# A change to a kernel

A Trainium2 kernel in raw Bass. Each change is traced through the code before it is run; then its result is given, and at the end why.

## The inputs

From the reference program:

~~~python
kernel_name = 'mk_adaln_d1_jaxref_r8_0bcd7a'
~~~

The reference program's inputs, by name, type and shape:

~~~text
L0_attn_x: float32 [2, 1024, 256]
L0_attn_W_qkvz: float32 [12288, 256]
L0_attn_W_ba: float32 [64, 256]
L0_attn_conv_w: float32 [8192, 4]
L0_attn_dt_bias: float32 [32]
L0_attn_A_log: float32 [32]
L0_attn_norm_w: float32 [128]
L0_attn_W_out: float32 [256, 4096]
L0_ffn_gate_weight: float32 [8, 256]
L0_ffn_gate_up_weights: float32 [8, 352, 256]
L0_ffn_down_weights: float32 [8, 256, 176]
L0_ffn_shared_gate_up: float32 [704, 256]
L0_ffn_shared_down: float32 [256, 352]
L0_c: float32 [2, 256]
L0_wmod: float32 [256, 1536]
~~~

## The kernel

This version passes the check below. Parts that the changes do not touch are left out, as marked.

~~~python
from contextlib import ExitStack
import numpy as np
import concourse.bass as bass
from concourse import mybir
F32 = mybir.dt.float32
F16 = mybir.dt.float16
BF16 = mybir.dt.bfloat16
ALU = mybir.AluOpType
ACT = mybir.ActivationFunctionType
AX_X = mybir.AxisListType.X
P = 128
BATCH, SEQ, DM = 2, 1024, 256
TOK = BATCH * SEQ
KT = DM // P
HQK, RATIO, HD = 16, 2, 128
HV = HQK * RATIO
CH = 128
NCH = SEQ // CH
UNITS = NCH * RATIO
GU = 8
NG = UNITS // GU
HALVES = HQK * BATCH
TAPS = 4
EPS_LN, EPS_RMS = 1e-5, 1e-6
C_T, C_X = 64.0, 4096.0
BS = 16
# ... lines 27 to 33 left out
NE, FE, FS = 8, 176, 352
PARTS = 3
FALL = NE * FE + FS
# ... lines 37 to 42 stand in the diff
ORDER = {
# ... lines 44 to 61 left out
def half_order(engine):
    return [tuple(int(part) if part.isdigit() else part for part in word.split(".")) for word in ORDER[engine].split()]
STAGE_B = {"Ba", "Bb", "Bc", "Be", "Z", "O", "Y"}
# ... lines 65 to 67 left out
class Half:
    def __init__(self, r, b, a=True, bb=True):
        self.r, self.b, self.a, self.bb = r, b, a, bb
# ... lines 71 to 73 left out
        self.fill = {f: i for i, f in enumerate(fills)}
# ... lines 75 to 81 stand in the diff
        return self.r * (2 * per) + (self.b * per + k)
    def before(self):
        return self.r * 2 + (self.b + 1)
    def loads_a(self, per):
        return self.r * per + ((self.b + 1) // 2 + 1) * per
# ... lines 87 to 102 left out
def build(nc, d_x, d_wqkv, d_wz, d_wo, d_conv, d_wba, d_dt, d_alog, d_norm, d_c, d_wmod,
          d_gate, d_wg, d_wu, d_wd, d_cst, d_lmask, d_ipat, d_expert, d_lower, out):
    rows_dram = nc.dram_tensor("gate_rows", (HALVES, UNITS * CH), F32).ap()
    cols_dram = nc.dram_tensor("gate_columns", (HALVES, P, 2, UNITS), F32).ap()
    n_dram = nc.dram_tensor("n_rows", (UNITS, P + 1, P), F32).ap()
    t_dram = nc.dram_tensor("block_inverses", (2, 2, UNITS, NB_, BS, BS), F16).ap()
    with ExitStack() as keep:
        def sb(name, shape, dt=F32, ctx=keep):
            return ctx.enter_context(nc.sbuf_tensor(name, shape, dt))
        def sem(name):
            return keep.enter_context(nc.semaphore(name))
        hT = sb("hT", [P, KT, TOK])
        accT = sb("accT", [P, KT, TOK])
# ... lines 116 to 193 stand in the diff
        s_eA = sem("exp_a_log")
# ... lines 195 to 200 left out
        s_rowsd = sem("rows_stored")
        with ExitStack() as c1:
            xT = sb("xT1", [P, KT, TOK], ctx=c1)
            xc = sb("xc1", [P, KT, TOK], ctx=c1)
            xsq = sb("xsq1", [P, KT, TOK], ctx=c1)
            diag = sb("diag1", [P, TOK], ctx=c1)
            small = sb("small1", [P, 2, TOK // P], ctx=c1)
            cT = sb("cT", [P, KT, BATCH], ctx=c1)
            scT = sb("scT", [P, KT, BATCH], ctx=c1)
            wmod = sb("wmod", [P, KT, 6 * DM], ctx=c1)
            wba = sb("wba", [P, KT, 2 * HV], ctx=c1)
# ... lines 212 to 214 left out
            NT = TOK // P
# ... lines 216 to 218 left out
            zz = sb("zz", [P, NT, HV], ctx=c1)
            z2 = sb("z2", [P, NT, HV], ctx=c1)
            pl = sb("pl", [P, NT, HV], ctx=c1)
# ... lines 222 to 229 stand in the diff
            pack_v = colpack[:].rearrange("p z (k b) (c h) -> p b z c k h", b=BATCH, h=RATIO)
# ... lines 231 to 241 stand in the diff
                sp.dma_start(rows_dram.rearrange("n (u t) -> (n u) t", t=CH).rearrange("(q p) t -> p q t", p=P),
                             rows[:]).then_inc(s_rowsd, 16)
# ... lines 244 to 265 stand in the diff
                                              start=(kt == 0), stop=(kt == KT - 1))
                mm.then_inc(s_ba, 1)
# ... lines 268 to 272 left out
                for q in range(4):
                    nc.tensor.transpose(psA[:, q, 0:P],
                                        colpack[:, 0, q * 8:(q + 1) * 8, :].rearrange("p n u -> p (n u)"), ident).then_inc(s_rows, 1)
            @block.scalar
# ... lines 277 to 284 stand in the diff
                for b in range(BATCH):
                    ps = psA[:, b, :].rearrange("p (c y k h) -> p c y k h", c=NCH, y=2, h=RATIO)
                    nc.scalar.activation(pack_v[:, b, 1], ps[:, :, 0], ACT.Sigmoid).then_inc(s_beta, 1)
            @block.gpsimd
            def _(pool):
                nc.gpsimd.memset(neghalf[:], -0.5).then_inc(s_half, 1)
# ... lines 291 to 316 stand in the diff
                    ins.then_inc(s_chain, 1)
                    dve.wait_ge(s_chain, count[0])
                a_ps = psA[:, 0:2, :].rearrange("p b (c y h) -> p (b c) y h", c=NCH, y=2)[:, :, 1, :]
                wide = lambda t: t[:].unsqueeze(1).to_broadcast([P, NT, HV])
# ... lines 321 to 342 left out
                for q in range(4):
                    dve.wait_ge(s_rows, q + 1)
                    nc.vector.tensor_copy(rows[:, q, :], psA[:, q, 0:P]).then_inc(s_rowsv, 1)
        s_init = sem("constants_set")
        s_mask = sem("masks_loaded")
# ... lines 348 to 353 stand in the diff
        free = [sem(f"bank{i}_free") for i in range(2)]
# ... lines 355 to 402 left out
        with ExitStack() as c2:
            def sb2(name, shape, dt=F32):
                return sb(name, shape, dt, ctx=c2)
# ... lines 406 to 408 left out
            TT = [sb2(f"TT{i}", [P, UNITS, P]) for i in range(2)]
            att = [sb2(f"att{i}", [P, UNITS, P]) for i in range(2)]
            Tw = sb2("Tw", [P, UNITS, P])
# ... lines 412 to 421 stand in the diff
            causal = sb2("causal", [P, P])
# ... lines 423 to 460 left out
            def ps2(name):
                return c2.enter_context(nc.psum_tensor(name, [P, BLK], F32))
# ... lines 463 to 482 left out
            def _(sp):
# ... lines 484 to 487 left out
                def blocks_step(h):
# ... lines 489 to 500 left out
                    for y_, (t, stored, landed) in enumerate(((T16, s_tst, s_t16), (TT16, s_ttst, s_tt16))):
# ... lines 502 to 504 left out
                        for k in range(NB_):
                            at = slice(k * BS, (k + 1) * BS)
                            sp.dma_start(t[at].rearrange("r z u i -> r (z u) i")[:, :, at],
                                         t_dram[y_, :, :, k].rearrange("z u r c -> r (z u) c")).then_inc(landed, 16)
# ... lines 509 to 523 stand in the diff
                        for e in ("pe", "act", "dve", "pool"):
                            sp.wait_ge(half_done[e], r * 2 + (b + 1))
                        sp.dma_start(wq[b][:], d_wqkv[bass.ds(r + 1, 1)].rearrange("a p k n -> p (a k) n")
                                     ).then_inc(ld_w[b], 16)
# ... lines 528 to 534 stand in the diff
                        sp.dma_start(wo[1 - b][:], d_wo[bass.ds(kz, 1)].rearrange("a p k n -> p (a k) n")
# ... lines 536 to 542 stand in the diff
                    sp.wait_ge(half_done[e], HALVES - 1)
# ... lines 544 to 549 stand in the diff
                def fill(h, f):
# ... lines 551 to 554 left out
                def step(h, s):
                    kind, a, b = s[0], h.pa, h.pb
# ... lines 557 to 563 stand in the diff
                            at = a * SEQ + hf * BLK
                            for kt in range(KT):
                                last = mm(ps[:], wq[a][:, kt, co:co + HD], hT[:, kt, at:at + BLK],
# ... lines 567 to 713 left out
            def _(act):
# ... lines 715 to 717 left out
                def step(h, s):
                    kind, a, b = s[0], h.pa, h.pb
                    if kind == "P":
                        i = TILES.index(s[1])
# ... lines 722 to 728 stand in the diff
                        if i == 2 and h.later:
                            act.wait_ge(s_ttf, h.A(2, 0))
                        for hf in range(2):
                            ps, done = content(h, (*s, hf))
                            at = TAPS - 1 + hf * BLK
                            nc.scalar.activation(raw[i % 2][:, at:at + BLK], ps[:], ACT.Copy).then_inc(done, 1)
                    elif kind == "conv":
# ... lines 736 to 738 left out
                        nc.scalar.activation(t, t, ACT.Silu).then_inc(s_silu2, 1)
                        if i == 1:
                            if h.later:
                                act.wait_ge(half_done["pe"], h.before())
                            act.wait_ge(s_silu2, h.A(4, 2))
# ... lines 744 to 750 stand in the diff
                        nc.scalar.activation(eg[a][:], col[a][:, 0, :], ACT.Exp).then_inc(s_exp, 1)
                    elif kind == "decay":
# ... lines 753 to 756 left out
                    elif kind == "R":
                        ps, done = content(h, s)
                        if h.later:
                            act.wait_ge(half_done["pe"], h.before())
# ... lines 761 to 860 left out
            def _(dve):
# ... lines 862 to 867 left out
                def step(h, s):
                    kind, a, b = s[0], h.pa, h.pb
                    if kind == "conv":
                        i = TILES.index(s[1])
                        for hf in range(2):
                            written(h, ("P", s[1], hf))
# ... lines 874 to 880 stand in the diff
                            dve.wait_ge(s_ttf, h.A(2, 0))
                        v.tensor_scalar(t, raw[i % 2][:, TAPS - 1:TAPS - 1 + SEQ], w[:, TAPS - 1:TAPS], None,
                                        ALU.mult).then_inc(s_conv, 1)
                        for j in range(1, TAPS):
                            dve.wait_ge(s_conv, h.A(16, 4 * i + j))
                            k = TAPS - 1 - j
                            v.scalar_tensor_tensor(t, raw[i % 2][:, k:k + SEQ], w[:, k:k + 1], t, ALU.mult,
                                                   ALU.add).then_inc(s_conv, 1)
                    elif kind == "S":
                        dve.wait_ge(s_qsum, h.A(1, 1))
                        v.tensor_scalar(msq[:], tx[0][:, 0:NCH], 1.0 / HD, EPS_RMS, ALU.mult,
                                        ALU.add).then_inc(s_msq, 1)
# ... lines 893 to 1079 left out
            def _(pool):
                g_ = nc.gpsimd
                def step(h, s):
# ... lines 1083 to 1094 left out
                    elif kind == "KK":
                        pool.wait_ge(s_nh, h.A(4, s[1] + 1))
                        us = slice(4 * s[1], 4 * s[1] + 4)
                        g_.tensor_tensor(N16[:, 1, us, :], gb[:, us, :], N16[:, 0, us, :],
                                         ALU.subtract).then_inc(s_nl, 1)
                    elif kind == "zero":
                        if s[1] == 0:
                            if h.later:
                                pool.wait_ge(half_done["pe"], h.before())
                                pool.wait_ge(half_done["dve"], h.before())
                            t = Tw[:].rearrange("p u i -> p (u i)")
# ... lines 1106 to 1112 stand in the diff
                        g = s[1]
                        pool.wait_ge(s_conv, h.A(16, 16))
                        waited_alone(pool)
                        g_.tensor_copy(XF[g], ipat[:, 0, :].unsqueeze(1).to_broadcast([P, GU, 64])).then_inc(s_xi, 1)
# ... lines 1117 to 1155 left out
                constants(pool)
# ... lines 1157 to 1163 stand in the diff
        s_rt = sem("router_steps")
        s_re = sem("router_exp")
# ... lines 1166 to 1171 stand in the diff
        s_y3 = sem("block_products")
        s_out = sem("block_done")
# ... lines 1174 to 1180 stand in the diff
            small = sb("small3", [P, 2, TOK // P], ctx=c3)
            wgate = sb("wgate", [P, KT, NE], ctx=c3)
            wg = sb("wg", [P, KT, FT * P], ctx=c3)
            wu = sb("wu", [P, KT, FT * P], ctx=c3)
            wd = sb("wd", [P, FT, DM], ctx=c3)
            expert = sb("expert", [PARTS * (NE + 1), FT * P], ctx=c3)
            expert16 = sb("expert16", [PARTS * (NE + 1), FT * P], BF16, ctx=c3)
            lower = sb("lower", [P, NE, NE], ctx=c3)
            lg = sb("lg", [P, NT, NE], ctx=c3)
            mx = sb("mx", [P, NT], ctx=c3)
            sm = sb("sm", [P, NT], ctx=c3)
            pr = sb("pr", [P, NT, NE], ctx=c3)
            gt = sb("gt", [P, NT, NE, NE], ctx=c3)
# ... lines 1194 to 1200 stand in the diff
            sg = [sb(f"sg{i}", [P, BLK], ctx=c3) for i in range(2)]
            gm = [sb(f"gm{i}", [P, BLK], ctx=c3) for i in range(2)]
            hid = [sb(f"hid{i}", [P, BLK], ctx=c3) for i in range(2)]
            psA = c3.enter_context(nc.psum_tensor("psA3", [P, 4, BLK], F32))
            psB = c3.enter_context(nc.psum_tensor("psB3", [P, 4, BLK], F32))
# ... lines 1206 to 1292 stand in the diff
                def step(ins):
                    count[0] += 1
# ... lines 1295 to 1301 stand in the diff
                step(v.tensor_reduce(sm[:], pr[:], AX_X, ALU.add))
                step(v.reciprocal(sm[:], sm[:]))
# ... lines 1304 to 1313 left out
                for z in range(PARTS):
                    step(v.tensor_copy(part16[:], comb[:]))
# ... lines 1316 to 1342 stand in the diff
    import concourse.bacc as bacc
# ... lines 1344 to 1349 left out
    wba = np.asarray(L0_attn_W_ba).reshape(HQK, 2, RATIO, DM).transpose(1, 0, 2, 3).reshape(2 * HV, DM)
    conv = np.asarray(L0_attn_conv_w)
# ... lines 1352 to 1356 left out
    down = np.asarray(L0_ffn_down_weights).transpose(0, 2, 1).reshape(NE * FE, DM)
# ... lines 1358 to 1370 left out
    earlier = np.broadcast_to(np.arange(NE)[None, :] < np.arange(NE)[:, None], (P, NE, NE)).astype(np.float32)
# ... lines 1372 to 1390 left out
~~~

## The check

Each version is built for the chip and then run in the instruction-level simulator with its race detector on. The run must end, and the outputs must be finite and agree with the reference within bounds. A version can fail by a data race, a semaphore race, a deadlock, NaN or inf, wrong values, a read of memory that it has not written, or a refusal by the build. The simulator fills memory that was never written with NaN and refuses most reads of bytes that still belong to an earlier tile.

## Change 1, to the kernel above

~~~diff
--- before.py
+++ after.py
@@ -37,6 +37,7 @@
 FT = -(-FALL // P)
 BLK = 512
 NBLK = TOK // BLK
+LN_T = TOK // P // BATCH
 FAR = -1.0e30
 TILES = ["k", "q", "v0", "v1"]
 TILE_COL = {"q": 0, "k": 1, "v0": 2, "v1": 3}
@@ -75,7 +76,12 @@
         self.per_bank = sum(len(bank_fills(s)) for s in half_order("pe")) // 2
         self.bank_base = sum(len(bank_fills(s)) for s in half_order("pe") if s[0] not in STAGE_B) // 2
     def steps(self, engine):
-        return [s for s in half_order(engine) if (self.bb if s[0] in STAGE_B else self.a)]
+        found = [s for s in half_order(engine) if (self.bb if s[0] in STAGE_B else self.a)]
+        if not self.bb and engine in ("act", "dve"):
+            first = [s for s in found if s[0] not in ("gates", "decay")]
+            at = first.index(("conv", "q")) + 1
+            return first[:at] + [s for s in found if s[0] in ("gates", "decay")] + first[at:]
+        return found
     def A(self, per, k):
         return self.r * (2 * per) + ((self.b + 1) * per + k)
     def B(self, per, k):
@@ -116,78 +122,93 @@
         mod = sb("mod", [P, 6, KT, BATCH])
         ident = sb("identity", [P, P])[:]
         neghalf = sb("neghalf", [P, RATIO])
+        means = sb("means", [P, P])[:]
+        stash = sb("stash", [P, KT, TOK])
         def layernorm_sems(tag):
             return {k: sem(f"{tag}_{k}") for k in
                     ("mean", "xc", "sq", "var", "ve", "sd", "newton", "diag", "wide", "xn", "h")}
-        def ln_pe(pe, s, mean_w, src, xc_sq, diag, ps_mean, ps_var):
+        def ln_pe(pe, s, mean_w, src, xc_sq, diag, ps_mean, ps_var, ready, products=None):
             for n in range(NBLK):
+                ready(n)
                 for kt in range(KT):
                     mm = nc.tensor.matmul(ps_mean[:, n, :], mean_w, src[:, kt, n * BLK:(n + 1) * BLK],
                                           start=(kt == 0), stop=(kt == KT - 1))
                 mm.then_inc(s["mean"], 1)
+            for g in range(BATCH):
+                pe.wait_ge(s["sq"], (g + 1) * NBLK // BATCH)
+                for t in range(g * LN_T, (g + 1) * LN_T):
+                    for kt in range(KT):
+                        mm = nc.tensor.matmul(ps_var[:, g, t:t + 1], xc_sq[:, kt, t * P:(t + 1) * P], mean_w[:, 0:1],
+                                              start=(kt == 0), stop=(kt == KT - 1))
+                mm.then_inc(s["var"], 1)
+            if products:
+                products()
             for n in range(NBLK):
-                pe.wait_ge(s["sq"], n + 1)
-                for t in range(n * BLK // P, (n + 1) * BLK // P):
-                    for kt in range(KT):
-                        mm = nc.tensor.matmul(ps_var[:, 0, t:t + 1], xc_sq[:, kt, t * P:(t + 1) * P], mean_w[:, 0:1],
-                                              start=(kt == 0), stop=(kt == KT - 1))
-            mm.then_inc(s["var"], 1)
-            for n in range(NBLK):
-                pe.wait_ge(s["diag"], n + 1)
+                pe.wait_ge(s["diag"], n // (NBLK // BATCH) + 1)
                 nc.tensor.matmul(ps_mean[:, n, :], mean_w, diag[:, n * BLK:(n + 1) * BLK], start=True,
                                  stop=True).then_inc(s["wide"], 1)
-        def ln_act(act, s, xc, xc_sq, small):
+        def ln_act(act, s, xc, xc_sq, small, shift):
             for n in range(NBLK):
                 act.wait_ge(s["xc"], n + 1)
                 nc.scalar.activation(xc_sq[:, :, n * BLK:(n + 1) * BLK], xc[:, :, n * BLK:(n + 1) * BLK],
                                      ACT.Square).then_inc(s["sq"], 1)
-            act.wait_ge(s["ve"], 1)
-            nc.scalar.activation(small[:, 1], small[:, 0], ACT.Sqrt).then_inc(s["sd"], 1)
-        def ln_dve(dve, s, src, xc, diag, small, ps_mean, ps_var, shift, scale):
+            for g in range(BATCH):
+                act.wait_ge(s["ve"], g + 1)
+                at = slice(g * LN_T, (g + 1) * LN_T)
+                nc.scalar.activation(small[:, 1, at], small[:, 0, at], ACT.Sqrt).then_inc(s["sd"], 1)
             for n in range(NBLK):
-                dve.wait_ge(s["mean"], n + 1)
-                nc.vector.tensor_tensor(xc[:, :, n * BLK:(n + 1) * BLK], src[:, :, n * BLK:(n + 1) * BLK],
-                                        ps_mean[:, n, :].unsqueeze(1).to_broadcast([P, KT, BLK]),
-                                        ALU.subtract).then_inc(s["xc"], 1)
-            ve, sd = small[:, 0], small[:, 1]
-            dve.wait_ge(s["var"], 1)
-            nc.vector.tensor_scalar(ve, ps_var[:, 0, 0:TOK // P], EPS_LN, None, ALU.add).then_inc(s["ve"], 1)
-            dve.wait_ge(s["sd"], 1)
-            nc.vector.reciprocal(sd, sd).then_inc(s["newton"], 1)
-            dve.wait_ge(s["newton"], 1)
-            nc.vector.tensor_tensor(ve, ve, sd, ALU.mult).then_inc(s["newton"], 1)
-            dve.wait_ge(s["newton"], 2)
-            nc.vector.tensor_tensor(ve, ve, sd, ALU.mult).then_inc(s["newton"], 1)
-            dve.wait_ge(s["newton"], 3)
-            nc.vector.tensor_scalar(ve, ve, -0.5, 1.5, ALU.mult, ALU.add).then_inc(s["newton"], 1)
-            dve.wait_ge(s["newton"], 4)
-            nc.vector.tensor_tensor(sd, ve, sd, ALU.mult).then_inc(s["newton"], 1)
-            dve.wait_ge(s["newton"], 5)
-            for t in range(TOK // P):
-                ins = nc.vector.tensor_scalar(diag[:, t * P:(t + 1) * P], ident, small[:, 1, t:t + 1], None, ALU.mult)
-                if t % (BLK // P) == BLK // P - 1:
-                    ins.then_inc(s["diag"], 1)
+                b = n // (NBLK // BATCH)
+                for kt in range(KT):
+                    act.wait_ge(s["xn"], KT * n + kt + 1)
+                    nc.scalar.activation(hT[:, kt, n * BLK:(n + 1) * BLK], xc[:, kt, n * BLK:(n + 1) * BLK],
+                                         ACT.Identity, bias=mod[:, shift, kt, b:b + 1]).then_inc(s["h"], 1)
+        def ln_centre(dve, s, n, src, xc, ps_mean):
+            dve.wait_ge(s["mean"], n + 1)
+            nc.vector.tensor_tensor(xc[:, :, n * BLK:(n + 1) * BLK], src[:, :, n * BLK:(n + 1) * BLK],
+                                    ps_mean[:, n, :].unsqueeze(1).to_broadcast([P, KT, BLK]),
+                                    ALU.subtract).then_inc(s["xc"], 1)
+        def ln_dve(dve, s, xc, diag, small, ps_mean, ps_var, scale, between=None):
+            for g in range(BATCH):
+                at = slice(g * LN_T, (g + 1) * LN_T)
+                ve, sd = small[:, 0, at], small[:, 1, at]
+                dve.wait_ge(s["var"], g + 1)
+                nc.vector.tensor_scalar(ve, ps_var[:, g, at], EPS_LN, None, ALU.add).then_inc(s["ve"], 1)
+                dve.wait_ge(s["sd"], g + 1)
+                nc.vector.reciprocal(sd, sd).then_inc(s["newton"], 1)
+                dve.wait_ge(s["newton"], 5 * g + 1)
+                nc.vector.tensor_tensor(ve, ve, sd, ALU.mult).then_inc(s["newton"], 1)
+                dve.wait_ge(s["newton"], 5 * g + 2)
+                nc.vector.tensor_tensor(ve, ve, sd, ALU.mult).then_inc(s["newton"], 1)
+                dve.wait_ge(s["newton"], 5 * g + 3)
+                nc.vector.tensor_scalar(ve, ve, -0.5, 1.5, ALU.mult, ALU.add).then_inc(s["newton"], 1)
+                dve.wait_ge(s["newton"], 5 * g + 4)
+                nc.vector.tensor_tensor(sd, ve, sd, ALU.mult).then_inc(s["newton"], 1)
+                dve.wait_ge(s["newton"], 5 * g + 5)
+                for t in range(g * LN_T, (g + 1) * LN_T):
+                    ins = nc.vector.tensor_scalar(diag[:, t * P:(t + 1) * P], ident, small[:, 1, t:t + 1], float(DM),
+                                                  ALU.mult, ALU.mult)
+                ins.then_inc(s["diag"], 1)
+            if between:
+                between()
             for n in range(NBLK):
+                b = n // (NBLK // BATCH)
                 dve.wait_ge(s["wide"], n + 1)
-                nc.vector.scalar_tensor_tensor(xc[:, :, n * BLK:(n + 1) * BLK], xc[:, :, n * BLK:(n + 1) * BLK],
-                                               float(DM), ps_mean[:, n, :].unsqueeze(1).to_broadcast([P, KT, BLK]),
-                                               ALU.mult, ALU.mult).then_inc(s["xn"], 1)
-            dve.wait_ge(s["xn"], NBLK)
-            for kt in range(KT):
-                for b in range(BATCH):
-                    nc.vector.tensor_scalar(hT[:, kt, b * SEQ:(b + 1) * SEQ], xc[:, kt, b * SEQ:(b + 1) * SEQ],
-                                            mod[:, scale, kt, b:b + 1], mod[:, shift, kt, b:b + 1],
-                                            ALU.mult, ALU.add).then_inc(s["h"], 1)
+                for kt in range(KT):
+                    t = xc[:, kt, n * BLK:(n + 1) * BLK]
+                    nc.vector.scalar_tensor_tensor(t, t, mod[:, scale, kt, b:b + 1], ps_mean[:, n, :],
+                                                   ALU.mult, ALU.mult).then_inc(s["xn"], 1)
         mid = keep.enter_context(ExitStack())
         normw = sb("normw", [P, 1], ctx=mid)
         s_load = sem("prepare_loads")
         s_loadc = sem("modulation_loads")
-        s_loadx = sem("x_loads")
+        s_loadm = sem("means_loaded")
+        s_loadi = sem("identity_loaded")
+        s_loadx = [sem(f"x_block{n}_loaded") for n in range(NBLK)]
+        s_ldx3 = sem("x_reloaded")
         s_ln = layernorm_sems("ln1")
         s_half = sem("neghalf_set")
         s_silu = sem("silu_c")
         s_mod = sem("mod_products")
-        s_modv = sem("mod_done")
         s_ba = sem("ba_products")
         s_chain = sem("gate_steps")
         s_link = sem("prepare_steps")
@@ -222,8 +243,7 @@
             gg = sb("gg", [P, NT, HV], ctx=c1)
             rows = sb("rows", [P, 4, P], ctx=c1)
             colpack = sb("colpack", [P, 2, HALVES, UNITS], ctx=c1)
-            cst1 = sb("cst1", [P, 2, P], ctx=c1)
-            tri, means = cst1[:, 0, :], cst1[:, 1, :]
+            tri = sb("tri", [P, P], ctx=c1)[:]
             gneg = sb("gneg", [P, 2, KT, BATCH], ctx=c1)
             psA = c1.enter_context(nc.psum_tensor("psA1", [P, 4, BLK], F32))
             psB = c1.enter_context(nc.psum_tensor("psB1", [P, 4, BLK], F32))
@@ -231,11 +251,14 @@
             block = c1.enter_context(nc.Block())
             @block.sync
             def _(sp):
+                sp.dma_start(means, d_cst[:, 3]).then_inc(s_loadm, 16)
+                for n in range(NBLK):
+                    at = slice(n * BLK, (n + 1) * BLK)
+                    sp.dma_start(xT[:, :, at], d_x[:, :, at]).then_inc(s_loadx[n], 16)
+                sp.dma_start(ident, d_cst[:, 0]).then_inc(s_loadi, 16)
                 for dst, src in ((cT[:], d_c), (wmod[:], d_wmod)):
                     sp.dma_start(dst, src).then_inc(s_loadc, 16)
-                for dst, src in ((cst1[:], d_cst[:, 2:4]), (ident, d_cst[:, 0]), (xT[:], d_x)):
-                    sp.dma_start(dst, src).then_inc(s_loadx, 16)
-                for dst, src in ((wba[:], d_wba), (dt[:], d_dt.partition_broadcast(P)),
+                for dst, src in ((tri, d_cst[:, 2]), (wba[:], d_wba), (dt[:], d_dt.partition_broadcast(P)),
                                  (alog[:], d_alog.partition_broadcast(P)), (normw[:], d_norm)):
                     sp.dma_start(dst, src).then_inc(s_load, 16)
                 sp.wait_ge(s_rowsv, 4)
@@ -244,22 +267,27 @@
                 sp.wait_ge(s_beta, 2)
                 for z in range(2):
                     sp.dma_start(cols_dram[:, :, z, :].rearrange("n p u -> p n u"), colpack[:, z]).then_inc(s_rowsd, 16)
-                sp.wait_ge(s_rowsd, 48)
             @block.tensor
             def _(pe):
-                pe.wait_ge(s_loadc, 32)
-                pe.wait_ge(s_silu, 1)
-                for m in range(6 * KT):
-                    for kt in range(KT):
-                        mm = nc.tensor.matmul(psB[:, 0, m * BATCH:(m + 1) * BATCH], wmod[:, kt, m * P:(m + 1) * P],
-                                              scT[:, kt, :], start=(kt == 0), stop=(kt == KT - 1))
-                mm.then_inc(s_mod, 1)
-                pe.wait_ge(s_modv, 1)
-                pe.wait_ge(s_loadx, 48)
-                ln_pe(pe, s_ln, means, xT, xsq, diag, psA, psB)
-                pe.wait_ge(s_ln["h"], KT * BATCH)
-                pe.wait_ge(s_load, 64)
+                def modulation():
+                    pe.wait_ge(s_loadc, 32)
+                    pe.wait_ge(s_silu, 1)
+                    for m in range(6 * KT):
+                        for kt in range(KT):
+                            mm = nc.tensor.matmul(psB[:, 2, m * BATCH:(m + 1) * BATCH], wmod[:, kt, m * P:(m + 1) * P],
+                                                  scT[:, kt, :], start=(kt == 0), stop=(kt == KT - 1))
+                    mm.then_inc(s_mod, 1)
+                def ready(n):
+                    if n == 0:
+                        pe.wait_ge(s_loadm, 16)
+                    pe.wait_ge(s_loadx[n], 16)
+                ln_pe(pe, s_ln, means, xT, xsq, diag, psA, psB, ready, modulation)
+                pe.wait_ge(s_load, 80)
+                pe.wait_ge(s_ln["wide"], NBLK)
                 for t in range(NT):
+                    if t % (BLK // P) == 0:
+                        pe.wait_ge(s_ln["xn"], KT * NBLK // BATCH * (t // LN_T + 1))
+                        pe.wait_ge(s_ln["h"], KT * (t * P // BLK + 1))
                     for kt in range(KT):
                         mm = nc.tensor.matmul(psA[:, t // 8, (t % 8) * 64:(t % 8) * 64 + 2 * HV],
                                               hT[:, kt, t * P:(t + 1) * P], wba[:, kt, :],
@@ -277,8 +305,8 @@
             def _(act):
                 act.wait_ge(s_loadc, 32)
                 nc.scalar.activation(scT[:], cT[:], ACT.Silu).then_inc(s_silu, 1)
-                ln_act(act, s_ln, xc, xsq, small)
-                act.wait_ge(s_load, 64)
+                ln_act(act, s_ln, xc, xsq, small, 0)
+                act.wait_ge(s_load, 80)
                 nc.scalar.activation(eA[:], alog[:], ACT.Exp).then_inc(s_eA, 1)
                 act.wait_ge(s_chain, 3)
                 nc.scalar.activation(uu[:], ab[:], ACT.Exp, scale=-1.0).then_inc(s_u, 1)
@@ -291,26 +319,28 @@
                 nc.gpsimd.memset(accT[:], 0.0).then_inc(s_half, 1)
             @block.vector
             def _(dve):
-                dve.wait_ge(s_mod, 1)
                 steps = [0]
                 def link(ins):
                     steps[0] += 1
                     ins.then_inc(s_link, 1)
                     dve.wait_ge(s_link, steps[0])
-                link(nc.vector.tensor_copy(mod[:].rearrange("p m k b -> p (m k b)"), psB[:, 0, 0:6 * KT * BATCH]))
-                for m in (1, 4):
-                    link(nc.vector.tensor_scalar(mod[:, m], mod[:, m], 1.0, None, ALU.add))
-                for i, m in enumerate((2, 5)):
-                    link(nc.vector.tensor_scalar(gneg[:, 0], mod[:, m], -1.0, None, ALU.mult))
-                    link(nc.vector.tensor_tensor(gneg[:, 1], mod[:, m], gneg[:, 0], ALU.max))
-                    link(nc.vector.tensor_scalar(gneg[:, 0], mod[:, m], 0.0, 2.0, ALU.is_ge, ALU.mult))
-                    link(nc.vector.tensor_scalar(gneg[:, 0], gneg[:, 0], -1.0, None, ALU.add))
-                    link(nc.vector.scalar_tensor_tensor(mod[:, m], gneg[:, 1], 0.25, gneg[:, 0], ALU.max, ALU.mult))
-                nc.vector.memset(gneg[:, 0], 0.0).then_inc(s_modv, 1)
-                dve.wait_ge(s_loadx, 48)
-                ln_dve(dve, s_ln, xT, xc, diag, small, psA, psB, 0, 1)
+                def modulation():
+                    dve.wait_ge(s_mod, 1)
+                    link(nc.vector.tensor_copy(mod[:].rearrange("p m k b -> p (m k b)"), psB[:, 2, 0:6 * KT * BATCH]))
+                    for m in (1, 4):
+                        link(nc.vector.tensor_scalar(mod[:, m], mod[:, m], 1.0, None, ALU.add))
+                    for i, m in enumerate((2, 5)):
+                        link(nc.vector.tensor_scalar(gneg[:, 0], mod[:, m], -1.0, None, ALU.mult))
+                        link(nc.vector.tensor_tensor(gneg[:, 1], mod[:, m], gneg[:, 0], ALU.max))
+                        link(nc.vector.tensor_scalar(gneg[:, 0], mod[:, m], 0.0, 2.0, ALU.is_ge, ALU.mult))
+                        link(nc.vector.tensor_scalar(gneg[:, 0], gneg[:, 0], -1.0, None, ALU.add))
+                        link(nc.vector.scalar_tensor_tensor(mod[:, m], gneg[:, 1], 0.25, gneg[:, 0], ALU.max, ALU.mult))
+                for n in range(NBLK):
+                    ln_centre(dve, s_ln, n, xT, xc, psA)
+                dve.wait_ge(s_loadi, 16)
+                ln_dve(dve, s_ln, xc, diag, small, psA, psB, 1, modulation)
                 dve.wait_ge(s_ba, 1)
-                dve.wait_ge(s_load, 64)
+                dve.wait_ge(s_load, 80)
                 count = [0]
                 def step(ins):
                     count[0] += 1
@@ -348,6 +378,7 @@
         s_alone = sem("waits_alone")
         half_done = {e: sem(f"half_done_{e}") for e in ("pe", "act", "dve", "pool")}
         ld_w = [sem(f"weights_loaded{i}") for i in range(2)]
+        ld_col = [sem(f"columns_loaded{i}") for i in range(2)]
         ld_zo = [sem(f"zo_loaded{i}") for i in range(2)]
         ld_gb = sem("rows_loaded")
         full = [sem(f"bank{i}_full") for i in range(2)]
@@ -412,10 +443,10 @@
             T16 = Tw[:].bitcast(F16).rearrange("p u i -> p (u i)").rearrange("p (z u i) -> p z u i", z=2, i=P)
             N16 = sb2("N16", [P, 2, UNITS, P], F16)
             XI = [sb2(f"XI{i}", [P, 2, GU, P], F16) for i in range(LV)]
-            gb = sb2("gb", [P, UNITS, P])
+            gb = stash[:, 0].rearrange("p (u i) -> p u i", i=P)
             raw = [sb2(f"raw{i}", [P, TAPS - 1 + SEQ]) for i in range(2)]
-            vT = sb2("vT", [P, RATIO, SEQ])
-            TT16 = vT[:].bitcast(F16).rearrange("p r (u i) -> p r u i", i=P)
+            vT = stash[:, 1].rearrange("p (r n) -> p r n", r=RATIO)
+            TT16 = vT.bitcast(F16).rearrange("p r (u i) -> p r u i", i=P)
             XF = [raw[g][:, 4:4 + GU * 64].rearrange("p (u i) -> p u i", u=GU) for g in range(NG)]
             sqr = [N16[:, g].bitcast(F32).rearrange("p u i -> p (u i)") for g in range(2)]
             NB = sb2("NB", [P, BS * BS])
@@ -509,15 +540,17 @@
                 for kh, b in ((0, 0), (0, 1)):
                     sp.dma_start(wq[b][:], d_wqkv[kh]).then_inc(ld_w[b], 16)
                     sp.dma_start(cw[b][:], d_conv[kh]).then_inc(ld_w[b], 16)
-                    sp.dma_start(col[b][:], cols_dram[BATCH * kh + b]).then_inc(ld_w[b], 16)
                     if b == 0:
-                        sp.dma_start(gb[:].rearrange("p u t -> p (u t)"),
+                        sp.wait_ge(s_rowsd, 48)
+                    sp.dma_start(col[b][:], cols_dram[BATCH * kh + b]).then_inc(ld_col[b], 16)
+                    if b == 0:
+                        sp.dma_start(stash[:, 0],
                                      rows_dram[0].partition_broadcast(P)).then_inc(ld_gb, 16)
                         sp.dma_start(wz[b][:], d_wz[kh]).then_inc(ld_zo[b], 16)
                         sp.dma_start(wo[b][:], d_wo[kh]).then_inc(ld_zo[b], 16)
                 blocks_step(Half(0, -1, bb=False))
                 sp.wait_ge(s_nl, 4)
-                sp.dma_start(gb[:].rearrange("p u t -> p (u t)"),
+                sp.dma_start(stash[:, 0],
                              rows_dram[1].partition_broadcast(P)).then_inc(ld_gb, 16)
                 with sp.Fori(0, HALVES // 2 - 1) as r:
                     for b in range(2):
@@ -528,7 +561,7 @@
                         sp.dma_start(cw[b][:], d_conv[bass.ds(r + 1, 1)].rearrange("a p i t -> p (a i) t")
                                      ).then_inc(ld_w[b], 16)
                         sp.dma_start(col[b][:], cols_dram[bass.ds(r * 2 + (b + 2), 1)].rearrange(
-                            "a p z u -> p (a z) u")).then_inc(ld_w[b], 16)
+                            "a p z u -> p (a z) u")).then_inc(ld_col[b], 16)
                         kz = r + b
                         sp.dma_start(wz[1 - b][:], d_wz[bass.ds(kz, 1)].rearrange("a p k n -> p (a k) n")
                                      ).then_inc(ld_zo[1 - b], 16)
@@ -536,7 +569,7 @@
                                      ).then_inc(ld_zo[1 - b], 16)
                         blocks_step(Half(r, b))
                         sp.wait_ge(s_nl, r * 8 + (b + 2) * 4)
-                        sp.dma_start(gb[:].rearrange("p u t -> p (u t)"),
+                        sp.dma_start(stash[:, 0],
                                      rows_dram[bass.ds(r * 2 + (b + 2), 1)].rearrange("a n -> (a n)"
                                      ).partition_broadcast(P)).then_inc(ld_gb, 16)
                 for e in ("pe", "act", "dve", "pool"):
@@ -544,6 +577,9 @@
                 sp.dma_start(wz[1][:], d_wz[HALVES // 2 - 1]).then_inc(ld_zo[1], 16)
                 sp.dma_start(wo[1][:], d_wo[HALVES // 2 - 1]).then_inc(ld_zo[1], 16)
                 blocks_step(Half(HALVES // 2 - 1, 0))
+                for e in ("pe", "act", "dve", "pool"):
+                    sp.wait_ge(half_done[e], HALVES)
+                sp.dma_start(stash[:], d_x).then_inc(s_ldx3, 16)
             @block.tensor
             def _(pe):
                 mm = nc.tensor.matmul
@@ -557,7 +593,7 @@
                     if kind == "P":
                         i = TILES.index(s[1])
                         if i == 0:
-                            pe.wait_ge(ld_w[a], h.loads_a(48))
+                            pe.wait_ge(ld_w[a], h.loads_a(32))
                         co = TILE_COL[s[1]] * HD
                         for hf in range(2):
                             ps, done = fill(h, (*s, hf))
@@ -722,7 +758,7 @@
                         if i >= 2 or h.later:
                             act.wait_ge(s_conv, h.A(16, 4 * i - 4))
                         if i == 0:
-                            act.wait_ge(ld_w[a], h.loads_a(48))
+                            act.wait_ge(ld_w[a], h.loads_a(32))
                             if h.later:
                                 act.wait_ge(s_xl, h.A(NX, 0))
                                 act.wait_ge(half_done["pe"], h.before())
@@ -744,7 +780,7 @@
                             nc.scalar.activation(sqr[1], t, ACT.Square).then_inc(s_sqr, 1)
                     elif kind == "gates":
                         act.wait_ge(ld_gb, h.A(16, 16))
-                        act.wait_ge(ld_w[a], h.loads_a(48))
+                        act.wait_ge(ld_col[a], h.loads_a(16))
                         if h.later:
                             act.wait_ge(half_done["dve"], h.before())
                         nc.scalar.activation(egl[a][:], gb[:, :, CH - 1], ACT.Exp).then_inc(s_exp, 1)
@@ -874,7 +910,7 @@
                         t = {"k": qk[a][:, 1, :], "q": qk[a][:, 0, :], "v0": vT[:, 0, :], "v1": vT[:, 1, :]}[s[1]]
                         w = cw[a][:, TILE_COL[s[1]], :]
                         if i == 0:
-                            dve.wait_ge(ld_w[a], h.loads_a(48))
+                            dve.wait_ge(ld_w[a], h.loads_a(32))
                             if h.later:
                                 dve.wait_ge(half_done["pe"], h.before())
                         if i == 2 and h.later:
@@ -1106,7 +1142,7 @@
                         else:
                             f = ("V", 3)
                             pool.wait_ge(full[h.bank(f)], h.nth(f))
-                            t = vT[:].rearrange("p r n -> p (r n)")
+                            t = vT.rearrange("p r n -> p (r n)")
                         waited_alone(pool)
                         g_.memset(t, 0.0).then_inc(s_zero, 1)
                     elif kind == "I":
@@ -1157,7 +1193,6 @@
                 run_halves(pool, "pool", step)
         mid.close()
         s_ld3 = sem("expert_loads")
-        s_ldx3 = sem("x_reloaded")
         s_ln2 = layernorm_sems("ln2")
         s_x1 = sem("x1_ready")
         s_lg = sem("logits")
@@ -1166,6 +1201,7 @@
         s_ct = sem("combine_transposed")
         s_ex = sem("experts_cast")
         s_cv = sem("combine_copied")
+        s_pc = sem("combine_products")
         s_gu = sem("hidden_products")
         s_sg = sem("silu_gate")
         s_g3 = sem("gated_steps")
@@ -1174,7 +1210,7 @@
         s_st = sem("stores")
         NT = TOK // P
         with ExitStack() as c3:
-            x3 = sb("x3", [P, KT, TOK], ctx=c3)
+            x3 = stash
             xc = sb("xc3", [P, KT, TOK], ctx=c3)
             xsq = sb("xsq3", [P, KT, TOK], ctx=c3)
             diag = sb("diag3", [P, TOK], ctx=c3)
@@ -1194,7 +1230,6 @@
             eq = sb("eq", [P, NT, NE, NE], ctx=c3)
             rank = sb("rank", [P, NT, NE], ctx=c3)
             comb = sb("comb", [P, NT, NE + 1], ctx=c3)
-            means = sb("means3", [P, P], ctx=c3)
             part16 = sb("part16", [P, NT, NE + 1], BF16, ctx=c3)
             parts = sb("parts", [P, NT, PARTS, NE + 1], ctx=c3)
             combT = sb("combT", [PARTS * (NE + 1), TOK], BF16, ctx=c3)
@@ -1206,87 +1241,96 @@
             pg, pu = [psA[:, 0], psA[:, 1]], [psA[:, 2], psA[:, 3]]
             pc, py = [psB[:, 0], psB[:, 1]], [psB[:, 2], psB[:, 3]]
             block = c3.enter_context(nc.Block())
-            PAIRS = SEQ // BLK
+            starts = [b * SEQ + r * BLK for r in range(SEQ // BLK) for b in range(BATCH)]
+            STEPS = NBLK * FT
             @block.sync
             def _(sp):
-                for dst, src in ((x3[:], d_x), (means[:], d_cst[:, 3])):
-                    sp.dma_start(dst, src).then_inc(s_ldx3, 16)
                 for dst, src in ((wgate[:], d_gate), (expert[:], d_expert), (lower[:], d_lower), (wg[:], d_wg),
                                  (wu[:], d_wu), (wd[:], d_wd)):
                     sp.dma_start(dst, src).then_inc(s_ld3, 16)
-                for r in range(PAIRS):
-                    for b in range(BATCH):
-                        sp.wait_ge(s_out, KT * (r * BATCH + b + 2))
-                        at = b * SEQ + r * BLK
-                        sp.dma_start(out[:, :, at:at + BLK], xc[:, :, at:at + BLK]).then_inc(s_st, 16)
+                for i, at in enumerate(starts):
+                    sp.wait_ge(s_out, KT * (i + 1))
+                    sp.dma_start(out[:, :, at:at + BLK], xc[:, :, at:at + BLK]).then_inc(s_st, 16)
                 sp.wait_ge(s_st, 16 * NBLK)
             @block.tensor
             def _(pe):
                 mm = nc.tensor.matmul
-                pe.wait_ge(s_x1, KT * BATCH)
-                ln_pe(pe, s_ln2, means[:], x3, xsq, diag, psA, psB)
-                pe.wait_ge(s_ln2["h"], KT * BATCH)
+                ln_pe(pe, s_ln2, means, x3, xsq, diag, psA, psB, lambda n: pe.wait_ge(s_x1, KT * (n + 1)))
                 pe.wait_ge(s_ld3, 16 * 6)
                 for t in range(NT):
+                    if t % (BLK // P) == 0:
+                        pe.wait_ge(s_ln2["h"], KT * (t * P // BLK + 1))
                     for kt in range(KT):
-                        last = mm(psA[:, 0, t * NE:(t + 1) * NE], hT[:, kt, t * P:(t + 1) * P], wgate[:, kt, :],
+                        last = mm(psB[:, 0, t * NE:(t + 1) * NE], hT[:, kt, t * P:(t + 1) * P], wgate[:, kt, :],
                                   start=(kt == 0), stop=(kt == KT - 1))
                 last.then_inc(s_lg, 1)
+                def hidden(n):
+                    f, at = n % FT, starts[n // FT]
+                    if n >= 2:
+                        pe.wait_ge(s_g3, 2 * n - 2)
+                    else:
+                        pe.wait_ge(s_ln2["xn"], KT * NBLK)
+                    for w, ps in ((wg, pg[n % 2]), (wu, pu[n % 2])):
+                        for kt in range(KT):
+                            last = mm(ps, w[:, kt, f * P:(f + 1) * P], hT[:, kt, at:at + BLK],
+                                      start=(kt == 0), stop=(kt == KT - 1))
+                    last.then_inc(s_gu, 1)
+                def combine(n):
+                    f, at = n % FT, starts[n // FT]
+                    mm(pc[n % 2], expert16[:, f * P:(f + 1) * P], combT[:, at:at + BLK], start=True,
+                       stop=True).then_inc(s_pc, 1)
+                def down(n):
+                    f = n % FT
+                    pe.wait_ge(s_g3, 2 * n + 2)
+                    if f == 0 and n:
+                        pe.wait_ge(s_out, KT * (n // FT))
+                    for nt in range(KT):
+                        last = mm(py[nt], wd[:, f, nt * P:(nt + 1) * P], hid[n % 2][:],
+                                  start=(f == 0), stop=(f == FT - 1))
+                    last.then_inc(s_y3, 1)
+                hidden(0)
+                hidden(1)
                 pe.wait_ge(s_rt, 11 + 3 * PARTS)
                 for t in range(NT):
                     last = nc.tensor.transpose(psB[0:PARTS * (NE + 1), t // 4, (t % 4) * P:(t % 4 + 1) * P],
                                                parts[:, t].rearrange("p z e -> p (z e)"), ident)
                 last.then_inc(s_ct, 1)
-                pe.wait_ge(s_cv, 1)
+                pe.wait_ge(s_cv, NBLK)
                 pe.wait_ge(s_ex, 1)
-                with pe.Fori(0, PAIRS) as r:
-                    for b in range(BATCH):
-                        tok = bass.ds(r * BLK + b * SEQ, BLK)
-                        for f in range(FT + 1):
-                            i = f % 2
-                            if f < FT:
-                                n = r * (BATCH * FT) + (b * FT + f)
-                                pe.wait_ge(s_g3, n * 2 + 2)
-                                for w, ps in ((wg, pg[i]), (wu, pu[i])):
-                                    for kt in range(KT):
-                                        mm(ps, w[:, kt, f * P:(f + 1) * P], hT[:, kt, tok],
-                                           start=(kt == 0), stop=(kt == KT - 1))
-                                mm(pc[i], expert16[:, f * P:(f + 1) * P], combT[:, tok], start=True,
-                                   stop=True).then_inc(s_gu, 1)
-                            if f > 0:
-                                n = r * (BATCH * FT) + (b * FT + f - 1)
-                                pe.wait_ge(s_g3, n * 2 + 6)
-                                if f == 1:
-                                    pe.wait_ge(s_out, r * (BATCH * KT) + (b * KT + KT))
-                                for nt in range(KT):
-                                    last = mm(py[nt], wd[:, f - 1, nt * P:(nt + 1) * P], hid[1 - i][:],
-                                              start=(f == 1), stop=(f == FT))
-                                last.then_inc(s_y3, 1)
+                combine(0)
+                combine(1)
+                for n in range(STEPS):
+                    down(n)
+                    if n + 2 < STEPS:
+                        hidden(n + 2)
+                        combine(n + 2)
             @block.scalar
             def _(act):
-                ln_act(act, s_ln2, xc, xsq, small)
+                ln_act(act, s_ln2, xc, xsq, small, 3)
                 act.wait_ge(s_ld3, 16 * 6)
                 nc.scalar.activation(expert16[:], expert[:], ACT.Copy).then_inc(s_ex, 1)
                 act.wait_ge(s_rt, 3)
                 nc.scalar.activation(pr[:], lg[:], ACT.Exp).then_inc(s_re, 1)
-                with act.Fori(0, PAIRS) as r:
-                    for b in range(BATCH):
-                        for f in range(FT):
-                            n = r * (BATCH * FT) + (b * FT + f)
-                            act.wait_ge(s_gu, n + 1)
-                            act.wait_ge(s_g3, n * 2 + 1)
-                            nc.scalar.activation(sg[f % 2][:], pg[f % 2], ACT.Silu).then_inc(s_sg, 1)
+                for n in range(STEPS):
+                    act.wait_ge(s_gu, n + 1)
+                    if n >= 2:
+                        act.wait_ge(s_g3, 2 * n - 3)
+                    nc.scalar.activation(sg[n % 2][:], pg[n % 2], ACT.Silu).then_inc(s_sg, 1)
             @block.vector
             def _(dve):
                 v = nc.vector
-                dve.wait_ge(s_ldx3, 32)
-                for kt in range(KT):
-                    for b in range(BATCH):
-                        t = x3[:, kt, b * SEQ:(b + 1) * SEQ]
-                        v.scalar_tensor_tensor(t, accT[:, kt, b * SEQ:(b + 1) * SEQ], mod[:, 2, kt, b:b + 1], t,
-                                               ALU.mult, ALU.add).then_inc(s_x1, 1)
-                dve.wait_ge(s_x1, KT * BATCH)
-                ln_dve(dve, s_ln2, x3, xc, diag, small, psA, psB, 3, 4)
+                dve.wait_ge(s_ldx3, 16)
+                for n in range(NBLK + 1):
+                    if n < NBLK:
+                        for kt in range(KT):
+                            t = x3[:, kt, n * BLK:(n + 1) * BLK]
+                            b = n // (NBLK // BATCH)
+                            v.scalar_tensor_tensor(t, accT[:, kt, n * BLK:(n + 1) * BLK], mod[:, 2, kt, b:b + 1], t,
+                                                   ALU.mult, ALU.add).then_inc(s_x1, 1)
+                    if n > 0:
+                        dve.wait_ge(s_x1, KT * n)
+                        ln_centre(dve, s_ln2, n - 1, x3, xc, psA)
+                ln_dve(dve, s_ln2, xc, diag, small, psA, psB, 4)
                 dve.wait_ge(s_lg, 1)
                 dve.wait_ge(s_ld3, 16 * 6)
                 count = [0]
@@ -1295,7 +1339,7 @@
                     ins.then_inc(s_rt, 1)
                     dve.wait_ge(s_rt, count[0])
                 per_e = lambda t: t[:].unsqueeze(2).to_broadcast([P, NT, NE])
-                step(v.tensor_copy(lg[:].rearrange("p t e -> p (t e)"), psA[:, 0, 0:NT * NE]))
+                step(v.tensor_copy(lg[:].rearrange("p t e -> p (t e)"), psB[:, 0, 0:NT * NE]))
                 step(v.tensor_reduce(mx[:], lg[:], AX_X, ALU.max))
                 step(v.tensor_tensor(lg[:], lg[:], per_e(mx), ALU.subtract))
                 dve.wait_ge(s_re, 1)
@@ -1316,27 +1360,23 @@
                     step(v.tensor_copy(parts[:, :, z], part16[:]))
                     step(v.tensor_tensor(comb[:], comb[:], parts[:, :, z], ALU.subtract))
                 dve.wait_ge(s_ct, 1)
-                v.tensor_copy(combT[:], psB[0:PARTS * (NE + 1)].rearrange("p n t -> p (n t)")).then_inc(s_cv, 1)
-                for i in range(2):
-                    v.memset(gm[i][:, 0:1], 0.0).then_inc(s_g3, 1)
-                    v.memset(gm[i][:, 1:2], 0.0).then_inc(s_g3, 1)
-                    v.memset(gm[i][:, 2:3], 0.0).then_inc(s_out, 1)
-                dve.wait_ge(s_g3, 4)
-                dve.wait_ge(s_out, 2)
-                with dve.Fori(0, PAIRS) as r:
-                    for b in range(BATCH):
-                        tok = bass.ds(r * BLK + b * SEQ, BLK)
-                        for f in range(FT):
-                            i = f % 2
-                            n = r * (BATCH * FT) + (b * FT + f)
-                            dve.wait_ge(s_sg, n + 1)
-                            v.tensor_tensor(gm[i][:], sg[i][:], pu[i], ALU.mult).then_inc(s_g3, 1)
-                            dve.wait_ge(s_g3, n * 2 + 5)
-                            v.tensor_tensor(hid[i][:], gm[i][:], pc[i], ALU.mult).then_inc(s_g3, 1)
-                        dve.wait_ge(s_y3, r * (BATCH * FT) + (b + 1) * FT)
-                        for nt in range(KT):
-                            v.scalar_tensor_tensor(xc[:, nt, tok], py[nt], mod[:, 5, nt, b:b + 1], x3[:, nt, tok],
-                                                   ALU.mult, ALU.add).then_inc(s_out, 1)
+                for n in range(NBLK):
+                    v.tensor_copy(combT[:, n * BLK:(n + 1) * BLK], psB[0:PARTS * (NE + 1), n]).then_inc(s_cv, 1)
+                def finish_block(i):
+                    at = starts[i]
+                    dve.wait_ge(s_y3, (i + 1) * FT)
+                    for nt in range(KT):
+                        v.scalar_tensor_tensor(xc[:, nt, at:at + BLK], py[nt], mod[:, 5, nt, at // SEQ:at // SEQ + 1],
+                                               x3[:, nt, at:at + BLK], ALU.mult, ALU.add).then_inc(s_out, 1)
+                for n in range(STEPS):
+                    dve.wait_ge(s_sg, n + 1)
+                    v.tensor_tensor(gm[n % 2][:], sg[n % 2][:], pu[n % 2], ALU.mult).then_inc(s_g3, 1)
+                    dve.wait_ge(s_g3, 2 * n + 1)
+                    dve.wait_ge(s_pc, n + 1)
+                    v.tensor_tensor(hid[n % 2][:], gm[n % 2][:], pc[n % 2], ALU.mult).then_inc(s_g3, 1)
+                    if n % FT == 0 and n:
+                        finish_block(n // FT - 1)
+                finish_block(NBLK - 1)
 def kernel(L0_attn_x, L0_attn_W_qkvz, L0_attn_W_ba, L0_attn_conv_w, L0_attn_dt_bias, L0_attn_A_log, L0_attn_norm_w,
            L0_attn_W_out, L0_ffn_gate_weight, L0_ffn_gate_up_weights, L0_ffn_down_weights, L0_ffn_shared_gate_up,
            L0_ffn_shared_down, L0_c, L0_wmod):
~~~

### Trace

1. The hunks, in order.
- Constants: `LN_T` = 2048/128/2 = 8.
- `steps`: act and dve move `gates` and `decay` behind `conv q` when `bb=False`.
- LN helpers: variance in two groups (psB banks 0, 1), per-block `xn` and `h`, shift on ScalarE. New kept tensors are `means` and `stash` (16 KiB).
- c1: loads split over `s_loadm`, `s_loadi`, `s_loadx[n]`. Modulation moves to psB bank 2. `s_load` is now 80. The tail `sp.wait_ge(s_rowsd, 48)` is removed.
- c2: `gb` and `vT` become views of `stash`, `ld_col` is split from `ld_w`, `s_rowsd` is waited in this block, and x is reloaded at the end.
- c3: `x3 = stash`, router logits in psB, MoE loop unrolled with `s_pc`.

2. LN counts. `sq` is waited at 2, then 4; four blocks give 4. `var` and `ve` rise once per group. Newton has five increments per group: g=0 waits 1..5, g=1 waits 6..10. `diag` rises once per group, and PE waits `n // 2 + 1` = 1,1,2,2. `xn` rises KT=2 per block, and ScalarE waits 1..8. Each count matches its producer.

3. LN arithmetic. `diag` holds ident times rstd times 256, and the means matmul divides by 256, so psA holds rstd. `xn` = xc·(1+scale)·rstd and `Identity` adds the shift. `mod` is finished by `modulation` through `link` before `xn`, and ScalarE waits on `xn`. The values close.

4. PSUM in LN1. DVE may read variance bank 0 while PE writes bank 1; these are separate banks. Modulation uses bank 2. The `wide` write to psA bank n follows `xc`, `sq`, `var` and `diag`, so the mean read is over. The gate product at t=0 writes bank 0 after `xn >= 4` (blocks 0, 1); at t=8 bank 1 is written after `xn >= 8`. Closed.

5. New loads. The five `s_load` transfers are tri, wba, dt, alog and normw: 5·16 = 80, as awaited. `ident` is first read by DVE behind `dve.wait_ge(s_loadi, 16)`. `means` is behind `s_loadm`. The old 48 for `s_loadx` has no printed reader left.

6. `ld_w` and `ld_col`. wq and cw give 32 per load, col gives 16. `loads_a(32)` gives 32 for b=-1, 32 for b=0 and 64 for b=1, r=0; `loads_a(16)` gives 16, 16, 32. The three printed waits for 48 became 32, and `gates` waits `ld_col`. Whether DVE reads `col` elsewhere is in lines left out.

7. Does the early x reload overwrite live `gb` or `vT`? `half_done` = HALVES is reached after `Half(HALVES // 2 - 1, 0)`, the last half with stage A; `before()` for the final half is (HALVES/2-1)·2+2 = HALVES. Stage B of that final half still runs. In earlier halves `gb` is reloaded after `blocks_step` and the wait on `s_nl`, and `vT` is rewritten behind `s_ttf`, both while stage B of the same half may run. The printed protocol therefore treats both as stage A buffers, and the reload is compatible with it.

8. Router and MoE. Logits go to psB bank 0 after all `h` for those tokens, so variance reads are over. `hidden(0)` and `hidden(1)` write psA behind `xn >= 8`. The transposes wait 11+9 = 20 steps, after the logits were copied out. `combine(0)` waits `s_cv` = 4, so psB is drained.

9. Loop by hand, FT = 14, STEPS = 56. n=0: gm gives `s_g3`=1, hid gives 2, and `down(0)` waits 2. `hidden(2)` waits 2, so pg[0], pu[0] and pc[0] are read. `sg` for n=2 waits 1, the first gm. n=14: `down(14)` waits `s_g3`=30 and `s_out`=2; DVE finishes hid(14), then `finish_block(0)` waits `s_y3`=14, reached by `down(13)`. There is no cycle. Reuse of hid[n%2] is covered because `combine(n)` follows `down(n-2)` on PE, and the Trainium skill's TensorE page states that matmuls complete in program order. n=55: `down(55)` waits 112, and `finish_block(3)` waits 56. Closed.

10. The removed `s_rowsd` wait. `rows` and `colpack` live in c1 and are read by three DMAs. Previously SP held the block open until 48. Now the block can end with those reads in flight, and `with ExitStack() as c1` frees the bytes. Is every c2 write to the same bytes behind the new wait? The wait stands only in SP, after `wq[0]` and `cw[0]` are issued. Only `col` and what follows it on SP, with readers of `ld_col` or `ld_gb`, inherit it.

11. c1 offsets: 3·16384 + 8192 + 128 + 32 + 12288 + 512, about 384 for the three left-out vectors, then seven [P,16,32] tensors at 2048 if lines 216 to 218 hold three of them. `rows` then begins near 85000, and `colpack` runs to about 91200. In c2, TT and att (32768), Tw, N16 (8192 each), XI (4096·LV) and raw (8216) follow lines 406 to 408, which are left out. With LV = 3, raw begins at about 61440 plus those lines. A pair of wq buffers and qk there would put raw on these bytes; a smaller sum would put later constants and working tensors there.

12. Early writers. ScalarE writes `raw` in step P after `ld_w`, DVE's `conv k` writes `qk` after `ld_w`, and `constants(pool)` exists. `gates`, the step that waits `ld_col`, has been moved behind `conv q`, so these writes precede any acquisition of `s_rowsd`. The DMA page says the completion semaphore is the ordering a DMA has; here the engine barrier at the block's end does not wait for SP's three DMAs. The early writes therefore do not wait for `s_rowsd`, and may be unordered with the reads of `rows` and `colpack` wherever the bytes coincide. The exact overlap depends on lines left out.

13. Space: c2 gains stash and means and loses gb and vT, a growth of 512 bytes; c3 loses x3 and its means. This is small.

14. Ranking. The arithmetic, counts and banks close. The fault most supported is the write-after-read on freed `rows`/`colpack` bytes at the entry to the second block; it is possible rather than proven, since the layout is partly unseen. A hidden `col` reader comes second. The forecast is a data race, with a pass remaining plausible.

Verdict before the run: it fails with a data race (chance of passing: 45 in 100).

### Result

The version passed the check. It also gave the right result on a Trainium2 chip.

## Why change 1 passed

A near version failed with a data race:

~~~text
PsumBankConflict: PSUM bank conflict (core 0): DVE READ(psB1) and the earlier PE WRITE(psB1) both use PSUM bank 4, partitions 0-31, and nothing orders them: the earlier instruction is PE instruction #33 and engine DVE is only synchronized with PE instructions through #24.
Prior Instruction I-111 :  PE Matmult out=[dt.float32@psB1_set+12:[[2048, 128], [1, 1]]] in=[dt.float32@means_set:[[128, 128], [1, 1]], dt.float32@xsq1_set+1536:[[4096, 128], [1, 128]]] start_tensor_calc=True stop_tensor_calc=False tile_size=(128, 128) tile_position=(0, 0) 
[cut]
~~~

From that version to this one:

~~~diff
--- before.py
+++ after.py
@@ -139,5 +139,5 @@
                 for t in range(g * LN_T, (g + 1) * LN_T):
                     for kt in range(KT):
-                        mm = nc.tensor.matmul(ps_var[:, 0, t:t + 1], xc_sq[:, kt, t * P:(t + 1) * P], mean_w[:, 0:1],
+                        mm = nc.tensor.matmul(ps_var[:, g, t:t + 1], xc_sq[:, kt, t * P:(t + 1) * P], mean_w[:, 0:1],
                                               start=(kt == 0), stop=(kt == KT - 1))
                 mm.then_inc(s["var"], 1)
@@ -173,5 +173,5 @@
                 ve, sd = small[:, 0, at], small[:, 1, at]
                 dve.wait_ge(s["var"], g + 1)
-                nc.vector.tensor_scalar(ve, ps_var[:, 0, at], EPS_LN, None, ALU.add).then_inc(s["ve"], 1)
+                nc.vector.tensor_scalar(ve, ps_var[:, g, at], EPS_LN, None, ALU.add).then_inc(s["ve"], 1)
                 dve.wait_ge(s["sd"], g + 1)
                 nc.vector.reciprocal(sd, sd).then_inc(s["newton"], 1)
@@ -275,5 +275,5 @@
                     for m in range(6 * KT):
                         for kt in range(KT):
-                            mm = nc.tensor.matmul(psB[:, 1, m * BATCH:(m + 1) * BATCH], wmod[:, kt, m * P:(m + 1) * P],
+                            mm = nc.tensor.matmul(psB[:, 2, m * BATCH:(m + 1) * BATCH], wmod[:, kt, m * P:(m + 1) * P],
                                                   scT[:, kt, :], start=(kt == 0), stop=(kt == KT - 1))
                     mm.then_inc(s_mod, 1)
@@ -327,5 +327,5 @@
                 def modulation():
                     dve.wait_ge(s_mod, 1)
-                    link(nc.vector.tensor_copy(mod[:].rearrange("p m k b -> p (m k b)"), psB[:, 1, 0:6 * KT * BATCH]))
+                    link(nc.vector.tensor_copy(mod[:].rearrange("p m k b -> p (m k b)"), psB[:, 2, 0:6 * KT * BATCH]))
                     for m in (1, 4):
                         link(nc.vector.tensor_scalar(mod[:, m], mod[:, m], 1.0, None, ALU.add))
~~~

The easiest place to break was splitting the variance into two groups. After `mm.then_inc(s["var"], 1)` for group 0, PE goes straight on to group 1, because its wait `pe.wait_ge(s["sq"], (g + 1) * NBLK // BATCH)` concerns ScalarE only. DVE meanwhile reads group 0.

The near version kept both groups in `ps_var[:, 0, ...]`. PE issues 8 mean matmuls, then 16 for group 0, which ends at #24, the point the message says DVE is synchronized through. Instruction #33 is the first matmul of t=12: 24 + 4·2 + 1. The operands agree: `psB1_set+12` and `xsq1_set+1536`, with 12·128 = 1536. The columns differ, but the bank is the same.

This version writes `ps_var[:, g, t:t + 1]` and reads `ps_var[:, g, at]`, so the two groups use different banks. Modulation moves from bank 1 to `psB[:, 2, ...]`, since bank 1 now holds group 1's variance.

The deciding rule is in the message and in the Trainium skill's PSUM page: two engines on one bank and quadrant collide even at disjoint columns. That page measures the collision as a hardware error, so the near version would likely do harm on a chip (not run).

The trace in hindsight. Step 4 found the deciding place and closed it rightly: "DVE may read variance bank 0 while PE writes bank 1". The forecast went wrong in steps 11, 12 and 14. Step 12 made the race hold only "wherever the bytes coincide", and step 11 put `raw` on the bytes of `rows` or `colpack` only on a guess about left-out lines, and never placed `qk` there. An address overlap was assumed, then ranked above everything checked.

The printed change treats the handover explicitly: `sp.wait_ge(s_rowsd, 48)` comes before the `col` load and everything after it on SP, and `steps` puts `gates` and `decay` after `conv q`. That supported only an open question. The clean run shows no unordered access there, but not whether placement or ordering prevents it.

Step 13 left out the first block. It gains `stash`, 16384 bytes, while `cst1` (1024) becomes `tri` and `means` (1024). The conclusion on space still stood. Step 10's "Only" was too narrow: the `wz[0]`, `wo[0]`, `wq[1]` and `cw[1]` loads also follow the wait on SP, so readers of `ld_zo[0]` and `ld_w[1]` inherit it too.

To carry over. When one PSUM result is split so that one engine reads the first part while TensorE writes the next, check that the parts lie in different banks (or at least different quadrants) and that nothing else uses the newly taken bank unordered with them. When a wait is moved past an SBUF buffer's release, call it a race only once a shared byte is shown and nothing else is found to order the two accesses.
